# Filler matmuls on TensorE in the attention tail, around the last output projections

A Trainium2 kernel in raw Bass, reviewed for correctness before it was run.

## The reference

~~~python
import numpy as np
import jax
import jax.numpy as jnp
def _softmax(x, axis=-1):
    return jax.nn.softmax(x, axis=axis)
def _gelu(x):
    return jax.nn.gelu(x, approximate=True)
def _silu(x):
    return jax.nn.silu(x)
def _sigmoid(x):
    return jax.nn.sigmoid(x)
def _layernorm(x, axis=-1, eps=1e-05):
    m = jnp.mean(x, axis=axis, keepdims=True)
    v = jnp.var(x, axis=axis, keepdims=True)
    return (x - m) / jnp.sqrt(v + eps)
def _scatter_add(tgt, idx, src, axis=0):
    return tgt.at[idx].add(src)
def _segment_sum(src, seg, n):
    return jax.ops.segment_sum(src, seg, n)
kernel_name = 'mk_decoder_preln_d1_seqx_r8_6743ec'
def setup_inputs(seed: int=0):
    np.random.seed(seed)
    _w = jnp.asarray
    def _rec_inputs():
        import jax
        import jax.numpy as jnp
        _rk = jax.random.key(seed)
        x = 0.0003765 + 1 * jax.random.normal(jax.random.fold_in(_rk, 1), (8, 128, 256), jnp.float32)
        _lenS = 128 - jax.random.randint(jax.random.fold_in(_rk, 7), (8,), 0, max(1, 128 // 4) + 1, jnp.int32)
        _lenS2 = 128 - jax.random.randint(jax.random.fold_in(_rk, 8), (8,), 0, max(1, 128 // 4) + 1, jnp.int32)
        _ctx_2048P = jax.random.normal(jax.random.fold_in(_rk, 11), (8, 16, 256), jnp.float32)
        _ctx_2048c = jax.random.dirichlet(jax.random.fold_in(_rk, 511), 0.3 * jnp.ones((16,), jnp.float32), (8, 128))
        _ctx_2048t = jnp.einsum('bsk,bkd->bsd', _ctx_2048c, _ctx_2048P)
        _ctx_2048t = _ctx_2048t * jax.lax.rsqrt(jnp.mean(jnp.square(_ctx_2048t)) + 1e-12) * 0.953939
        ctx_2048 = -0.000292821 + 1.00034 * (_ctx_2048t + 0.3 * jax.random.normal(jax.random.fold_in(_rk, 611), (8, 128, 256), jnp.float32))
        return (x, ctx_2048)
    x, ctx_2048 = _rec_inputs()
    def _L0_attn_setup():
        import jax, jax.numpy as jnp
        import numpy as np
        HEADS = 16
        key = jax.random.key(seed)
        ks = jax.random.split(key, 5)
        B, T, D = (2, 256, 256)
        s = 0.02
        return {'x': jax.random.normal(ks[0], (B, T, D), dtype=jnp.float32), 'Wq': jax.random.normal(ks[1], (D, D), dtype=jnp.float32) * s, 'Wk': jax.random.normal(ks[2], (D, D), dtype=jnp.float32) * s, 'Wv': jax.random.normal(ks[3], (D, D), dtype=jnp.float32) * s, 'Wo': jax.random.normal(ks[4], (D, D), dtype=jnp.float32) * s}
    _L0_attn_all = _L0_attn_setup()
    _L0_attn_in = {k: v for k, v in _L0_attn_all.items() if k in ('Wq', 'Wk', 'Wv', 'Wo')}
    del _L0_attn_all
    def _L0_xattn_setup():
        import jax, jax.numpy as jnp
        import numpy as np
        key = jax.random.key(seed)
        k1, k2, k3, k4, k5 = jax.random.split(key, 5)
        B, D_MODEL, L = (2, 128, 256)
        HEAD_DIM = 8
        H = D_MODEL // HEAD_DIM
        return {'k': jax.random.normal(k1, (B, D_MODEL, L), dtype=jnp.float32), 'v': jax.random.normal(k2, (B, D_MODEL, L), dtype=jnp.float32), 'q': jax.random.normal(k3, (B, D_MODEL, L), dtype=jnp.float32), 'ssm_kernel': jax.random.normal(k4, (H, L), dtype=jnp.float32), 'D': jax.random.normal(k5, (H,), dtype=jnp.float32), 'head_dim': HEAD_DIM}
    _L0_xattn_all = _L0_xattn_setup()
    _L0_xattn_in = {k: v for k, v in _L0_xattn_all.items() if k in ('ssm_kernel', 'D')}
    del _L0_xattn_all
    def _L0_ffn_setup():
        import jax, jax.numpy as jnp
        import numpy as np
        BLOCK_SIZE = 32
        HIDDEN_SIZE = 256
        MLP_DIM = 2048
        NVFP4_LUT = jnp.array([0.0, 0.5, 1.0, 1.5, 2.0, 3.0, 4.0, 6.0, 0.0, -0.5, -1.0, -1.5, -2.0, -3.0, -4.0, -6.0], dtype=jnp.float32)
        def dequant_nvfp4(W_packed, scales, block=BLOCK_SIZE):
            N = W_packed.shape[0]
            low = W_packed & 15
            high = W_packed >> 4 & 15
            idx = jnp.stack([low, high], axis=-1).reshape(N, -1)
            vals = NVFP4_LUT[idx]
            K = vals.shape[1]
            vals = vals.reshape(N, K // block, block) * scales[:, :, None]
            return vals.reshape(N, K)
        key = jax.random.key(seed)
        ks = jax.random.split(key, 7)
        x = jax.random.normal(ks[0], (4, 32, HIDDEN_SIZE), dtype=jnp.float32)
        gate_W_packed = jax.random.randint(ks[1], (MLP_DIM, HIDDEN_SIZE // 2), 0, 32, dtype=jnp.int32)
        gate_scales = jax.random.uniform(ks[2], (MLP_DIM, HIDDEN_SIZE // BLOCK_SIZE), dtype=jnp.float32) * 0.1 + 0.001
        up_W_packed = jax.random.randint(ks[3], (MLP_DIM, HIDDEN_SIZE // 2), 0, 32, dtype=jnp.int32)
        up_scales = jax.random.uniform(ks[4], (MLP_DIM, HIDDEN_SIZE // BLOCK_SIZE), dtype=jnp.float32) * 0.1 + 0.001
        down_W_packed = jax.random.randint(ks[5], (HIDDEN_SIZE, MLP_DIM // 2), 0, 32, dtype=jnp.int32)
        down_scales = jax.random.uniform(ks[6], (HIDDEN_SIZE, MLP_DIM // BLOCK_SIZE), dtype=jnp.float32) * 0.1 + 0.001
        return {'x': x, 'gate_W_packed': gate_W_packed, 'gate_scales': gate_scales, 'up_W_packed': up_W_packed, 'up_scales': up_scales, 'down_W_packed': down_W_packed, 'down_scales': down_scales}
    _L0_ffn_all = _L0_ffn_setup()
    _L0_ffn_in = {k: v for k, v in _L0_ffn_all.items() if k in ('gate_W_packed', 'gate_scales', 'up_W_packed', 'up_scales', 'down_W_packed', 'down_scales')}
    del _L0_ffn_all
    return {'x': x, 'ctx_2048': ctx_2048, 'L0_attn_Wq': _L0_attn_in['Wq'], 'L0_attn_Wk': _L0_attn_in['Wk'], 'L0_attn_Wv': _L0_attn_in['Wv'], 'L0_attn_Wo': _L0_attn_in['Wo'], 'L0_xattn_ssm_kernel': _L0_xattn_in['ssm_kernel'], 'L0_xattn_D': _L0_xattn_in['D'], 'L0_ffn_gate_W_packed': _L0_ffn_in['gate_W_packed'], 'L0_ffn_gate_scales': _L0_ffn_in['gate_scales'], 'L0_ffn_up_W_packed': _L0_ffn_in['up_W_packed'], 'L0_ffn_up_scales': _L0_ffn_in['up_scales'], 'L0_ffn_down_W_packed': _L0_ffn_in['down_W_packed'], 'L0_ffn_down_scales': _L0_ffn_in['down_scales']}
def reference(x, ctx_2048, L0_attn_Wq, L0_attn_Wk, L0_attn_Wv, L0_attn_Wo, L0_xattn_ssm_kernel, L0_xattn_D, L0_ffn_gate_W_packed, L0_ffn_gate_scales, L0_ffn_up_W_packed, L0_ffn_up_scales, L0_ffn_down_W_packed, L0_ffn_down_scales):
    import jax
    import jax.numpy as jnp
    def _L0_attn_ref(x, Wq, Wk, Wv, Wo):
        import jax, jax.numpy as jnp
        import numpy as np
        HEADS = 16
        B, T, _ = x.shape
        H = HEADS
        Dh = Wq.shape[1] // H
        q = (x @ Wq).reshape(B, T, H, Dh)
        k = (x @ Wk).reshape(B, T, H, Dh)
        v = (x @ Wv).reshape(B, T, H, Dh)
        scores = jnp.einsum('bthd,bshd->bhts', q, k)
        mask = jnp.tril(jnp.ones((T, T), dtype=scores.dtype))
        scores = scores * mask
        attn = jax.nn.softmax(scores / T ** 0.5, axis=-1)
        out = jnp.einsum('bhts,bshd->bthd', attn, v).reshape(B, T, H * Dh)
        return out @ Wo
    def _L0_xattn_ref(k, v, q, ssm_kernel, D, head_dim):
        import jax, jax.numpy as jnp
        import numpy as np
        B, HD, L = k.shape
        H = HD // head_dim
        fft_size = 2 * L
        k_ = k.reshape(B, H, head_dim, L)
        v_ = v.reshape(B, H, head_dim, L)
        q_ = q.reshape(B, H, head_dim, L)
        kv = jnp.einsum('bhil,bhjl->bijhl', k_, v_)
        kv_f = jnp.fft.rfft(kv, n=fft_size)
        kernel_f = jnp.fft.rfft(ssm_kernel, n=fft_size)
        y = jnp.fft.irfft(kv_f * kernel_f, n=fft_size)[..., :L]
        out = y + kv * D[None, None, None, :, None]
        out = jnp.einsum('bijhl,bhil->bjhl', out, q_)
        out = jnp.transpose(out, (0, 2, 1, 3)).reshape(B, H * head_dim, L)
        return out.astype(k.dtype)
    def _L0_ffn_ref(x, gate_W_packed, gate_scales, up_W_packed, up_scales, down_W_packed, down_scales):
        import jax, jax.numpy as jnp
        import numpy as np
        BLOCK_SIZE = 32
        HIDDEN_SIZE = 256
        MLP_DIM = 2048
        NVFP4_LUT = jnp.array([0.0, 0.5, 1.0, 1.5, 2.0, 3.0, 4.0, 6.0, 0.0, -0.5, -1.0, -1.5, -2.0, -3.0, -4.0, -6.0], dtype=jnp.float32)
        def dequant_nvfp4(W_packed, scales, block=BLOCK_SIZE):
            N = W_packed.shape[0]
            low = W_packed & 15
            high = W_packed >> 4 & 15
            idx = jnp.stack([low, high], axis=-1).reshape(N, -1)
            vals = NVFP4_LUT[idx]
            K = vals.shape[1]
            vals = vals.reshape(N, K // block, block) * scales[:, :, None]
            return vals.reshape(N, K)
        B, S, H = x.shape
        xt = x.reshape(B * S, H)
        Wg = dequant_nvfp4(gate_W_packed, gate_scales)
        Wu = dequant_nvfp4(up_W_packed, up_scales)
        Wd = dequant_nvfp4(down_W_packed, down_scales)
        gate = jnp.einsum('th,nh->tn', xt, Wg)
        up = jnp.einsum('th,nh->tn', xt, Wu)
        gelu = jnp.tanh(0.7978845608028654 * (gate + 0.044715 * gate ** 3)) * gate * 0.5 + gate * 0.5
        inter = gelu * up
        out = jnp.einsum('tn,hn->th', inter, Wd)
        return out.reshape(B, S, H)
    x = x + _L0_attn_ref(_layernorm(x, axis=-1), L0_attn_Wq, L0_attn_Wk, L0_attn_Wv, L0_attn_Wo)
    x = x + _L0_xattn_ref(ctx_2048, ctx_2048, _layernorm(x, axis=-1), L0_xattn_ssm_kernel, L0_xattn_D, 8)
    x = x + _L0_ffn_ref(_layernorm(x, axis=-1), L0_ffn_gate_W_packed, L0_ffn_gate_scales, L0_ffn_up_W_packed, L0_ffn_up_scales, L0_ffn_down_W_packed, L0_ffn_down_scales)
    return x
_drawn_inputs = setup_inputs
def setup_inputs(seed=0):
    import zlib
    import numpy as np
    out = dict(_drawn_inputs(seed))
    spreads = {}
    factors = {'L0_attn_Wq': 8.0, 'L0_attn_Wk': 8.0, 'L0_attn_Wv': 3.317, 'L0_attn_Wo': 3.328}
    for name, (base, spread) in spreads.items():
        noise = np.random.default_rng([zlib.crc32(name.encode()), seed]).standard_normal(out[name].shape)
        drawn = base * np.exp(spread * noise) if base else spread * noise
        out[name] = jnp.asarray(drawn.astype(out[name].dtype))
    for name, factor in factors.items():
        out[name] = (out[name] * factor).astype(out[name].dtype)
    return out
~~~

## The kernel before

This version passed the check below.

Parts that the change does not touch are left out, as marked.

~~~python
from contextlib import ExitStack
import concourse.bass as bass
from concourse import mybir
F32, F16, BF16, I32 = mybir.dt.float32, mybir.dt.float16, mybir.dt.bfloat16, mybir.dt.int32
F8, U8 = mybir.dt.float8e4, mybir.dt.uint8
ACT = mybir.ActivationFunctionType
ALU = mybir.AluOpType
AX = mybir.AxisListType
P = 128
B = 8
D = 256
CHUNKS = D // P
H = 16
DH = D // H
HD = 8
NPAIR = 5
NSLOT = 8
DIAG = 11
YROW = 52
MLP = 2048
STEPS = MLP // D
UNITS = STEPS * 4
RW = 4
HALF = 512
EPS = 1e-5
SCALE = 1.0 / 128 ** 0.5
NEG = -1.0e30
W_GAIN = 16.0
MAX_GAIN = 8.0
DECODE_GAIN = 2.0 ** 6 * W_GAIN
UP_SCALE = 1.0 / W_GAIN
def build(nc, x_d, ctx_d, wqkv_d, wo_d, ker_d, skip_d, gu_scale_d, down_scale_d, codes_d, out_d):
    scr = nc.dram_tensor("qk_scratch", (2, 2, 2, DH, H, HALF), F16, kind="Internal").ap()
    ctx = ExitStack()
    with ctx:
        def sb(name, shape, dt=F32):
            return ctx.enter_context(nc.sbuf_tensor(name, shape, dt))
        def sem(name):
            return ctx.enter_context(nc.semaphore(name))
        def view(ap, dims, offset=0):
            return bass.AP(ap.tensor, ap.offset + offset, [list(ap.ap[0])] + [list(d) for d in dims])
        X = sb("X", [P, B, D])
        XN = sb("XN", [P, B, D])
# ... lines 44 to 52 left out
        KVR = 4
        KV = arena[:, 3072:5632].rearrange("p (r m n) -> p r m n", r=KVR, m=2)
        T = arena[:, 5632:9728].rearrange("p (h l) -> p h l", h=H)
        Z = arena[:, 0:4096].rearrange("p (r n) -> p r n", r=2)
# ... lines 57 to 59 left out
        SOON = 2
# ... lines 61 to 74 left out
        QK = sb("QK", [P, 2, 2, H // 2, HALF], F16)
        late = QK[:, 0].rearrange("p a b c -> p (a b c)").bitcast(F32)
        VR = 4
        val = late[:, 0:2048].rearrange("p (r t) -> p r t", r=VR)
        IR = 4
# ... lines 80 to 82 left out
        PR = 4
        PT = sb("PT", [P, PR, 4, P])
# ... lines 85 to 96 left out
        R = sb("R", [P, 2, 2 * H, HD])
# ... lines 98 to 108 left out
        em = sb("em", [P, 4, H])
        ident = sb("ident", [P, P])
        anti = sb("anti", [P, P])
        identb = sb("identb", [P, P], BF16)
# ... lines 113 to 121 left out
        psum = ctx.enter_context(nc.psum_tensor("bank", [P, 8, 512], F32))
# ... lines 123 to 171 left out
        CONV_EARLY = 8
        EARLY = 4
        DECODE_AHEAD = 7
        WARM = (18, 4, 6)
        ORDER = ([(j, n, g) for g in range(2) for j in range(EARLY) for n in range(2)]
# ... lines 177 to 274 left out
        def _(pool):
            g_ = nc.gpsimd
            z = [0]
            def own(ins):
                z[0] += 1
                ins.then_inc(s_zero, 1)
                pool.wait_ge(s_zero, z[0])
            own(g_.memset(ident[:, :], 0.0))
            g_.affine_select(out=ident[:, :], in_=ident[:, :], compare_op=ALU.not_equal, fill=1.0, base=0,
                             pattern=[[-1, P]], channel_multiplier=1).then_inc(s_const, 1)
            own(g_.memset(anti[:, :], 0.0))
            g_.affine_select(out=anti[:, :], in_=anti[:, :], compare_op=ALU.not_equal, fill=1.0,
                             base=-(P - 1), pattern=[[1, P]], channel_multiplier=1).then_inc(s_const, 1)
            own(g_.memset(nhalf[:, :], -0.5))
# ... lines 289 to 305 left out
            for m, keep, base in ((above, ALU.is_ge, 0), (below, ALU.is_ge, -1)):
                sign = 1 if m is above else -1
                own(g_.memset(m[:, :], 0.0))
                for rows in half:
                    own(g_.affine_select(out=m[rows, :], in_=m[rows, :], compare_op=keep, fill=NEG, base=base,
                                         pattern=[[-sign, 65]], channel_multiplier=sign))
            own(g_.memset(swapb[:, :], 0.0))
            for base in (-64, 64):
                own(g_.affine_select(out=swapb[:, :], in_=swapb[:, :], compare_op=ALU.not_equal, fill=1.0,
                                     base=base, pattern=[[-1, P]], channel_multiplier=1))
            own(g_.memset(nextb[:, :], 0.0))
            own(g_.memset(prevb[:, :], 0.0))
            for rows in half:
                own(g_.affine_select(out=nextb[rows, 63:P], in_=nextb[rows, 63:P], compare_op=ALU.not_equal, fill=1.0,
                                     base=0, pattern=[[-1, 65]], channel_multiplier=1))
                own(g_.affine_select(out=nextb[rows, 0:63], in_=nextb[rows, 0:63], compare_op=ALU.not_equal, fill=1.0,
                                     base=0, pattern=[[0, 63]], channel_multiplier=1))
                own(g_.affine_select(out=prevb[rows, 0:64], in_=prevb[rows, 0:64], compare_op=ALU.not_equal, fill=1.0,
                                     base=1, pattern=[[-1, 64]], channel_multiplier=1))
                own(g_.affine_select(out=prevb[rows, 64:P], in_=prevb[rows, 64:P], compare_op=ALU.not_equal, fill=1.0,
                                     base=-63, pattern=[[0, 64]], channel_multiplier=1))
            own(g_.memset(identb[:, :], 0.0))
            g_.affine_select(out=identb[:, :], in_=identb[:, :], compare_op=ALU.not_equal, fill=1.0, base=0,
                             pattern=[[-1, P]], channel_multiplier=1).then_inc(s_const, 1)
            def products(h):
# ... lines 331 to 342 left out
            own(g_.memset(later[:, :], 1.0))
            g_.affine_select(out=later[:, :], in_=later[:, :], compare_op=ALU.is_gt, fill=0.0, base=0,
                             pattern=[[-1, P]], channel_multiplier=1).then_inc(s_const, 1)
            own(g_.memset(guard[:, :], 0.0))
            own(g_.affine_select(out=guard[:, :], in_=guard[:, :], compare_op=ALU.not_equal, fill=NEG,
                                 base=-(P - 1), pattern=[[0, 1]], channel_multiplier=1))
            own(g_.memset(identh[:, :], 0.0))
            g_.affine_select(out=identh[:, :], in_=identh[:, :], compare_op=ALU.not_equal, fill=1.0, base=0,
                             pattern=[[-1, P]], channel_multiplier=1).then_inc(s_const, 1)
            def max_pieces(b):
# ... lines 353 to 875 left out
                                 view(Z[:, b % 2], [[NSLOT, H * HD], [1, NSLOT]], 1024 * half),
                                 AX.X, ALU.add).then_inc(s_r, 1)
            def gate_up(u):
                ve.wait_ge(s_gel, u + 1)
                ve.wait_ge(s_u, u + 1)
                v_.scalar_tensor_tensor(out=val[:, u % VR], in0=bank[2 * (u % 2) + 1][:, :], scalar=UP_SCALE,
                                        in1=val[:, u % VR], op0=ALU.mult, op1=ALU.mult).then_inc(s_act, 1)
            def act_lo(u):
                ve.wait_ge(s_ih, u + 1)
                if u >= IR:
                    ve.wait_ge(s_down, u - IR + 1)
                v_.tensor_tensor(il[:, u % IR], val[:, u % VR], ih[:, u % IR], ALU.subtract).then_inc(s_ilv, 1)
            def stats_ffn(b):
                ve.wait_ge(s_rt, b + 1)
                v_.tensor_tensor(X[:, b, :], X[:, b, :], bank[6][:, 0:D], ALU.add).then_inc(s_x2, 1)
                ve.wait_ge(s_x2, b + 1)
                ln_stats(2, b)
            def stats_cross(b):
                ve.wait_ge(s_x1, b + 1)
                ln_stats(1, b)
            def ffn_lo(b):
                ve.wait_ge(s_yth, b + 1)
                v_.tensor_tensor(xTl[:, :, P * b:P * b + P],
                                 bank[7][:, 0:D].rearrange("p (c t) -> p c t", c=2),
                                 xTh[:, :, P * b:P * b + P], ALU.subtract).then_inc(s_ytl, 1)
            def decode_codes(j):
                codes_split(j)
                codes_join(j)
            skip_tap(0)
            skip_tap(1)
            x_lo(2)
            x_lo(3)
            skip_tap(2)
            q_lo(0, 2)
            skip_tap(3)
            skip_tap(4)
            skip_tap(5)
            products(0)
            skip_tap(6)
            q_lo(0, 3)
            skip_tap(7)
            q_lo(1, 0)
            q_lo(1, 1)
            products(1)
            q_lo(1, 2)
            q_lo(1, 3)
            skip_tap(8)
            skip_tap(9)
            skip_tap(10)
            products(2)
            skip_tap(11)
            skip_tap(12)
            products(3)
            products(4)
            products(5)
            skip_tap(13)
            products(6)
            products(7)
            products(8)
            pair_max(0, 0)
            products(9)
            pair_max(0, 1)
            products(10)
            decode_codes(0)
            products(11)
            pair_max(1, 0)
            products(12)
            pair_max(1, 1)
            pair_max(2, 0)
            products(13)
            pair_max(2, 1)
            products(14)
            w_lo(0)
            skip_tap(14)
            products(15)
            pair_max(3, 0)
            skip_tap(15)
            decode_codes(1)
            pair_max(3, 1)
            pair_max(4, 0)
            normalise(0)
            pair_max(4, 1)
            pair_max(5, 0)
            w_lo(1)
            stats_cross(0)
            normalise(1)
            decode_codes(2)
            pair_max(5, 1)
            stats_cross(1)
            normalise(2)
            pair_max(6, 0)
            sum_slots(0, 0)
            pair_max(6, 1)
            stats_cross(2)
            sum_slots(0, 1)
            normalise(3)
            stats_ffn(0)
            pair_max(7, 0)
            sum_slots(1, 0)
            pair_max(7, 1)
            sum_slots(1, 1)
            stats_cross(3)
            normalise(4)
            stats_ffn(1)
            ffn_lo(0)
            sum_slots(2, 0)
            w_lo(2)
            normalise(5)
            sum_slots(2, 1)
            stats_cross(4)
            stats_ffn(2)
            sum_slots(3, 0)
            ffn_lo(1)
            normalise(6)
            sum_slots(3, 1)
            normalise(7)
            ffn_lo(2)
            stats_ffn(3)
            stats_cross(5)
            stats_cross(6)
            decode_codes(3)
            ffn_lo(3)
            stats_cross(7)
            sum_slots(4, 0)
            sum_slots(4, 1)
            gate_up(0)
            sum_slots(5, 0)
            stats_ffn(4)
            gate_up(1)
            w_lo(3)
            sum_slots(5, 1)
            gate_up(2)
            act_lo(0)
            act_lo(1)
            gate_up(3)
            gate_up(4)
            act_lo(2)
            sum_slots(6, 0)
            sum_slots(6, 1)
            stats_ffn(5)
            sum_slots(7, 0)
            stats_ffn(6)
            act_lo(3)
            ffn_lo(4)
            sum_slots(7, 1)
            gate_up(5)
            stats_ffn(7)
            ffn_lo(5)
            act_lo(4)
            act_lo(5)
            ffn_lo(6)
            gate_up(6)
            ffn_lo(7)
            gate_up(7)
            act_lo(6)
            for u in range(2 * EARLY, UNITS):
                for j in late_decode(u, 0):
                    codes_split(j)
                for j in late_decode(u, 1):
                    codes_join(j)
                for j in late_decode(u, 4):
                    w_lo(j)
                gate_up(u)
            ve.wait_ge(s_ih, UNITS)
            v_.tensor_tensor(il[:, (UNITS - 1) % IR], val[:, (UNITS - 1) % VR], ih[:, (UNITS - 1) % IR],
                             ALU.subtract).then_inc(s_il_last, 1)
            for b in range(B):
                if b in (0, 4, 6):
                    ve.wait_ge(s_down, UNITS - 1 + b // 4 + b // 6)
                v_.scalar_tensor_tensor(out=XN[:, b, :], in0=bank[4 + b // 2][:, D * (b % 2):D * (b % 2) + D],
                                        scalar=1.0 / W_GAIN, in1=X[:, b, :],
                                        op0=ALU.mult, op1=ALU.add).then_inc(s_fin, 1)
        @block.tensor
        def _(pe):
            t_ = nc.tensor
            mmul = t_.matmul
            pe.wait_ge(s_const, 1)
            def keep_busy(n):
                for _ in range(n):
                    mmul(bank[7][:, 0:P], ident[:, :], ident[:, :], start=True, stop=True)
            def transpose_x(g):
                for pr in range(2 * g, 2 * g + 2):
                    if g == 0:
                        keep_busy(WARM[pr])
                    for b in (2 * pr, 2 * pr + 1):
                        pe.wait_ge(s_xn[0], b + 1)
                        if pr >= 2 and b % 2 == 0:
                            pe.wait_ge(s_xtl, pr - 1)
                        for c in range(2):
                            last = t_.transpose(bank[pr % 2][:, 256 * (b % 2) + P * c:256 * (b % 2) + P * c + P],
                                                XN[:, b, P * c:P * c + P], ident[:, :])
                    last.then_inc(s_xt, 1)
            def three(out, ah, al, bh, bl, chunks):
                n = 0
                for c in chunks:
                    for a, w in ((ah, bh), (ah, bl), (al, bh)):
                        ins = mmul(out, a(c), w(c), start=(n == 0), stop=(n == 3 * len(chunks) - 1))
                        n += 1
                return ins
            def project_qk(g):
                pe.wait_ge(s_xtl, 2 * g + 2)
                for n in range(4):
                    if g:
                        pe.wait_ge(s_qkl, n + 1)
                    k, m = n // 2, n % 2
                    pe.wait_ge(s_wl, k + 1)
                    three(bank[2 + n][:, :],
                          lambda c: wqkvh[:, c, k, P * m:P * m + P], lambda c: wqkvl[:, c, k, P * m:P * m + P],
                          lambda c: xTh[:, c, HALF * g:HALF * g + HALF], lambda c: xTl[:, c, HALF * g:HALF * g + HALF],
                          range(2)).then_inc(s_qk, 1)
            def project_v(g):
                for b in range(4 * g, 4 * g + 4):
                    if b == 0:
                        pe.wait_ge(s_wl, 3)
                    if b >= 2:
                        pe.wait_ge(s_vs, b - 1)
                    three(bank[6 + b % 2][:, 0:D],
                          lambda c: xTh[:, c, P * b:P * b + P], lambda c: xTl[:, c, P * b:P * b + P],
                          lambda c: wqkvh[:, c, 2, :], lambda c: wqkvl[:, c, 2, :], range(2)).then_inc(s_v, 1)
            transpose_x(0)
            keep_busy(WARM[2])
            project_qk(0)
            transpose_x(1)
            project_v(0)
            project_qk(1)
            project_v(1)
            pe.wait_ge(s_qkl, 8)
            reader = {6: (s_vs, B), 7: (s_vs, B)}
            def take(n, last_reader, count):
                pe.wait_ge(*reader[n])
                reader[n] = (last_reader, count)
            def convolve(h, lc):
                if h >= CONV_EARLY:
                    take(6 + lc, s_ys[lc], 2 * h + 2)
                elif h >= 2:
                    pe.wait_ge(s_ys[lc], 2 * (h - 1))
                out = conv_bank(h, lc)[:, 0:320]
                if lc == 0:
                    pe.wait_ge(s_tdiag, h + 1)
                    pe.wait_ge(s_kv[0], h + 1)
                    mmul(out, T[:, h, 0:P], KV[:, h % KVR, 0, :], start=True, stop=True).then_inc(s_y[0], 1)
                else:
                    mmul(out, T[:, h, P:2 * P], KV[:, h % KVR, 0, :], start=True, stop=False)
                    pe.wait_ge(s_kv[1], h + 1)
                    mmul(out, T[:, h, 0:P], KV[:, h % KVR, 1, :], start=False, stop=True).then_inc(s_y[1], 1)
            def causal(banks, transposed):
                half = [slice(0, 64), slice(64, P)]
                for k in range(2):
                    for par in range(2):
                        rows = half[par]
                        if transposed:
                            pick = (identb if par else swapb) if k == 0 else prevb
                            m, cut, first = (below, 1, 64) if k == 0 else (below, 0, 0)
                        else:
                            pick = (swapb if par else identb) if k == 0 else nextb
                            m, cut, first = (above, 0, 0) if k == 0 else (above, 1, 64)
                        mmul(view(banks[par][:, :], [[P, 4], [1, 64]], first), pick[rows, :],
                             view(m[rows, cut:cut + 64], [[0, 4], [1, 64]]),
                             start=(k == 0), stop=False, skip_group_check=True)
            def scores(b, p):
                n = 2 * b + p
                if n == 0:
                    pe.wait_ge(s_xtl, 4)
                    pe.wait_ge(s_const, 5)
                else:
                    pe.wait_ge(s_max, n)
                causal(bank[0:2], False)
                for j in range(4):
                    for par in range(2):
                        pair = 4 * p + j
                        rows = slice(64 * par, 64 * par + 48)
                        last = mmul(bank[par][:, P * j:P * j + P], QK[rows, b // 4, 0, pair, P * (b % 4):P * (b % 4) + P],
                                    QK[rows, b // 4, 1, pair, P * (b % 4):P * (b % 4) + P], start=False, stop=(j == 3),
                                    skip_group_check=True)
                last.then_inc(s_s, 1)
            def scores_t(b, p):
                n = 2 * b + p
                if n == 0:
                    for lc in range(2):
                        pe.wait_ge(s_ys[lc], 2 * CONV_EARLY)
                    pe.wait_ge(s_minus, 64)
                else:
                    pe.wait_ge(s_exp, n)
                causal(bank[2:4], True)
                for j in range(4):
                    pair = 4 * p + j
                    for par in range(2):
                        rows = slice(64 * par, 64 * par + 50)
                        last = mmul(bank[2 + par][:, P * j:P * j + P], QK[rows, b // 4, 1, pair, P * (b % 4):P * (b % 4) + P],
                                    QK[rows, b // 4, 0, pair, P * (b % 4):P * (b % 4) + P], start=False, stop=(j == 3),
                                    skip_group_check=True)
                last.then_inc(s_stt, 1)
            def attend(b, g):
                n = 4 * b + g
                pe.wait_ge(s_exp, n // 2 + 1)
                if g == 0:
                    if b == 0:
                        pe.wait_ge(s_vs, B)
                        pe.wait_ge(s_const, 7)
                    if b >= 2:
                        pe.wait_ge(s_och, 4 * (b - 2) + 2)
                for j in range(4):
                    last = mmul(bank[4 + b % 2][32 * j:32 * j + DH + 1, P * g:P * g + P], vaug[:, b, 4 * g + j, :],
                                PT[:, n % PR, j, :], start=True, stop=True)
                last.then_inc(s_pv, 1)
            def gate_and_up(u):
                j, nib, g = ORDER[u]
                if u == 0:
                    pe.wait_ge(s_max, 2 * B)
                    pe.wait_ge(s_exp, 2 * B)
                if (j, nib) == (0, 0):
                    pe.wait_ge(s_ytl, 4 * g + 4)
                pe.wait_ge(s_ffl, j + 1)
                for w, (out, signal) in enumerate(((bank[2 * (u % 2)], s_g), (bank[2 * (u % 2) + 1], s_u))):
                    if u >= 2:
                        pe.wait_ge(s_gel if w == 0 else s_act, u - 1)
                    col = slice(256 * w + P * nib, 256 * w + P * nib + P)
                    three(out[:, :],
                          lambda c: Wh[j % RW][:, c, col], lambda c: Wl[j % RW][:, c, col],
                          lambda c: xTh[:, c, HALF * g:HALF * g + HALF],
                          lambda c: xTl[:, c, HALF * g:HALF * g + HALF], range(2)).then_inc(signal, 1)
            def down(u):
                j, nib, g = ORDER[u]
                if (j, nib) == (0, 0):
                    if g == 0:
                        pe.wait_ge(s_och, 4 * B)
                    else:
                        pe.wait_ge(s_x1, B)
                        pe.wait_ge(s_qx, B)
                        pe.wait_ge(s_ytl, B)
                if u < UNITS - 1:
                    pe.wait_ge(*lo_done(u))
                else:
                    pe.wait_ge(s_il_last, 1)
                for tt in range(4):
                    b = 4 * g + tt
                    out = bank[4 + b // 2][:, D * (b % 2):D * (b % 2) + D]
                    t = slice(P * tt, P * tt + P)
                    for n, (a, w) in enumerate(((ih, Wh), (ih, Wl), (il, Wh))):
                        last = mmul(out, a[:, u % IR, t], w[j % RW][:, nib, 512:768],
                                    start=((j, nib) == (0, 0) and tt % 2 == 0 and n == 0),
                                    stop=((j, nib) == (STEPS - 1, 1) and n == 2),
                                    skip_group_check=True)
                    if tt == 3 or tt == 1 and u == UNITS - 1:
                        last.then_inc(s_down, 1)
            def row_scores(b, p):
                if p == 0 and b % 4 == 0:
                    for k in range(2):
                        pe.wait_ge(s_pack[b // 4][k], 64)
                scores(b, p)
            def key_scores(b, p):
                if p == 0:
                    pe.wait_ge(s_rows[b % 2], 32 * (b // 2 + 1))
                scores_t(b, p)
            def add_cross(b):
                take(6, s_x2, b + 1)
                pe.wait_ge(s_r, 2 * b + 2)
                for c in range(2):
                    last = t_.transpose(bank[6][:, P * c:P * c + P],
                                        R[:, b % 2, H * c:H * c + H, :].rearrange("p h i -> p (h i)"), ident[:, :])
                last.then_inc(s_rt, 1)
            def turn_heads(b):
                take(7, s_ott, b + 1)
                pe.wait_ge(s_och, 4 * b + 4)
                for c in range(2):
                    last = t_.transpose(bank[7][:, P * c:P * c + P], o_sb[:, b % 2, P * c:P * c + P],
                                        ident[:, :])
                last.then_inc(s_ot, 1)
            def turn_max(b):
                take(7, s_mt, b + 1)
                pe.wait_ge(s_mch, b + 1)
                mmul(bank[7][0:2 * H, 0:P], mp[:, b % 2, :], identh[:, :], start=True, stop=True).then_inc(s_mpt, 1)
            def turn_query(b):
                take(6, s_qx, b + 1)
                pe.wait_ge(s_xn[1], b + 1)
                for c in range(2):
                    last = t_.transpose(bank[6][:, P * c:P * c + P], XN[:, b, P * c:P * c + P], ident[:, :])
                last.then_inc(s_qt, 1)
            def turn_values(b):
                pe.wait_ge(s_pvs, b + 1)
                for g in range(4):
                    last = t_.transpose(bank[4 + b % 2][:, P * g:P * g + P], pvs[:, b % 2, P * g:P * g + P],
                                        ident[:, :])
                last.then_inc(s_tok, 1)
                take(6, s_och, 4 * b + 1)
                mmul(bank[6][:, 0:272], later[:, :], vaug[:, b, :, :],
                     start=True, stop=True).then_inc(s_suf, 1)
            def project_out(b):
                take(7, s_x1, b + 1)
                pe.wait_ge(s_ott, b + 1)
                if b == 0:
                    pe.wait_ge(s_w[3], 16)
                mmul(bank[7][:, 0:D], ident[:, :], X[:, b, :], start=True, stop=False)
                for c in range(2):
                    last = mmul(bank[7][:, 0:D], oT[:, b % 2, c, :], wo[:, c, :], start=False, stop=(c == 1))
                last.then_inc(s_proj, 1)
            def turn_ffn(b):
                take(7, s_ytl, b + 1)
                pe.wait_ge(s_xn[2], b + 1)
                for c in range(2):
                    last = t_.transpose(bank[7][:, P * c:P * c + P], XN[:, b, c::2], ident[:, :])
                last.then_inc(s_yt, 1)
            convolve(0, 0)
            convolve(0, 1)
            convolve(1, 0)
            convolve(1, 1)
            convolve(2, 0)
            convolve(2, 1)
            convolve(3, 0)
            convolve(3, 1)
            convolve(4, 0)
            convolve(4, 1)
            convolve(5, 0)
            convolve(5, 1)
            row_scores(0, 0)
            convolve(6, 0)
            convolve(6, 1)
            row_scores(0, 1)
            convolve(7, 0)
            convolve(7, 1)
            convolve(8, 0)
            convolve(8, 1)
            row_scores(1, 0)
            convolve(9, 0)
            turn_max(0)
            convolve(9, 1)
            convolve(10, 0)
            row_scores(1, 1)
            convolve(10, 1)
            convolve(11, 0)
            row_scores(2, 0)
            convolve(11, 1)
            convolve(12, 0)
            turn_max(1)
            row_scores(2, 1)
            convolve(12, 1)
            key_scores(0, 0)
            row_scores(3, 0)
            convolve(13, 0)
            key_scores(0, 1)
            convolve(13, 1)
            convolve(14, 0)
            attend(0, 0)
            attend(0, 1)
            attend(0, 2)
            attend(0, 3)
            convolve(14, 1)
            key_scores(1, 0)
            row_scores(3, 1)
            convolve(15, 0)
            convolve(15, 1)
            row_scores(4, 0)
            turn_values(0)
            key_scores(1, 1)
            turn_max(2)
            row_scores(4, 1)
            attend(1, 0)
            attend(1, 1)
            turn_max(3)
            attend(1, 2)
            turn_heads(0)
            row_scores(5, 0)
            project_out(0)
            attend(1, 3)
            key_scores(2, 0)
            turn_values(1)
            key_scores(2, 1)
            attend(2, 0)
            row_scores(5, 1)
            attend(2, 1)
            turn_heads(1)
            attend(2, 2)
            turn_query(0)
            attend(2, 3)
            project_out(1)
            key_scores(3, 0)
            turn_values(2)
            attend(3, 0)
            turn_max(4)
            key_scores(3, 1)
            row_scores(6, 0)
            attend(3, 1)
            attend(3, 2)
            attend(3, 3)
            turn_heads(2)
            row_scores(6, 1)
            key_scores(4, 0)
            turn_query(1)
            project_out(2)
            key_scores(4, 1)
            attend(4, 0)
            turn_max(5)
            turn_values(3)
            row_scores(7, 0)
            attend(4, 1)
            add_cross(0)
            attend(4, 2)
            turn_heads(3)
            key_scores(5, 0)
            attend(4, 3)
            project_out(3)
            turn_query(2)
            row_scores(7, 1)
            turn_max(6)
            key_scores(5, 1)
            attend(5, 0)
            attend(5, 1)
            turn_values(4)
            turn_max(7)
            attend(5, 2)
            key_scores(6, 0)
            add_cross(1)
            attend(5, 3)
            turn_ffn(0)
            attend(6, 0)
            attend(6, 1)
            turn_heads(4)
            key_scores(6, 1)
            turn_values(5)
            project_out(4)
            turn_query(3)
            key_scores(7, 0)
            attend(6, 2)
            attend(6, 3)
            add_cross(2)
            attend(7, 0)
            attend(7, 1)
            key_scores(7, 1)
            turn_heads(5)
            turn_values(6)
            turn_ffn(1)
            attend(7, 2)
            attend(7, 3)
            turn_query(4)
            project_out(5)
            turn_values(7)
            turn_heads(6)
            add_cross(3)
            turn_ffn(2)
            project_out(6)
            turn_heads(7)
            project_out(7)
            turn_ffn(3)
            turn_query(5)
            gate_and_up(0)
            turn_query(6)
            gate_and_up(1)
            add_cross(4)
            gate_and_up(2)
            gate_and_up(3)
            turn_query(7)
            gate_and_up(4)
            add_cross(5)
            down(0)
            gate_and_up(5)
            down(1)
            turn_ffn(4)
            add_cross(6)
            down(2)
            gate_and_up(6)
            down(3)
            turn_ffn(5)
            add_cross(7)
            gate_and_up(7)
            turn_ffn(6)
            down(4)
            turn_ffn(7)
            down(5)
            for u in range(2 * EARLY, UNITS):
                gate_and_up(u)
                down(u - 2)
            down(UNITS - 2)
            down(UNITS - 1)
def kernel(x, ctx_2048, L0_attn_Wq, L0_attn_Wk, L0_attn_Wv, L0_attn_Wo, L0_xattn_ssm_kernel, L0_xattn_D,
           L0_ffn_gate_W_packed, L0_ffn_gate_scales, L0_ffn_up_W_packed, L0_ffn_up_scales,
           L0_ffn_down_W_packed, L0_ffn_down_scales):
    import numpy as np
    import concourse.bacc as bacc
    from concourse.bass_utils import run_bass_kernel_spmd
    def arr(a):
        return np.asarray(a)
    def regroup(a, axis):
        a = arr(a)
        a = np.moveaxis(a, axis, 0)
        a = a.reshape(2, 4, 2, DH, D).transpose(0, 2, 1, 3, 4).reshape(D, D)
        return np.moveaxis(a, 0, axis)
    keys = arr(ctx_2048).transpose(2, 0, 1).reshape(2, P, B, H, HD)[:, ::-1]
    keys = np.concatenate([keys, keys[..., :4]], axis=-1)
    def dims_first(a):
        return arr(a).reshape(D, 2, H // 2, DH).transpose(0, 1, 3, 2).reshape(D, D)
    wqkv = np.stack([dims_first(L0_attn_Wq), dims_first(L0_attn_Wk), regroup(L0_attn_Wv, 1)])
    wo = regroup(L0_attn_Wo, 0)
    kernel_rows = np.zeros((H, 384), np.float32)
    kernel_rows[:, 128:] = arr(L0_xattn_ssm_kernel)
    def by_step(rows):
        k = rows.shape[1]
        return rows.reshape(STEPS, P, 2, k).transpose(0, 3, 2, 1).reshape(STEPS, k, 2 * P)
    down_codes = arr(L0_ffn_down_W_packed).T.reshape(STEPS, P, D)
    codes = np.concatenate([by_step(arr(L0_ffn_gate_W_packed)), by_step(arr(L0_ffn_up_W_packed)), down_codes],
                           axis=2)
    gu_scale = np.concatenate([by_step(arr(L0_ffn_gate_scales)), by_step(arr(L0_ffn_up_scales))], axis=2)
    down_scale = arr(L0_ffn_down_scales).T
    nc = bacc.Bacc("TRN2", target_bir_lowering=False, num_devices=1, dynamic_dma_scratch_size=1024)
    named = [("x", arr(x)), ("ctx", keys), ("wqkv", wqkv), ("wo", wo), ("ker", kernel_rows),
             ("skip", arr(L0_xattn_D)), ("gu_scale", gu_scale), ("down_scale", down_scale), ("codes", codes)]
    arrays, args = {}, []
    for name, a in named:
        a = np.ascontiguousarray(a)
        arrays[f"in_{name}"] = a
        args.append(nc.dram_tensor(f"in_{name}", a.shape, mybir.dt.from_np(a.dtype), kind="ExternalInput").ap())
    out = nc.dram_tensor("out", (B, P, D), F32, kind="ExternalOutput").ap()
    build(nc, *args, out)
    r = run_bass_kernel_spmd(nc, [arrays], core_ids=[0])
    return r.results[0]["out"]
~~~

## The change

The change keeps TensorE active through the waits late in the attention phase, so that its clock does not fall back before the feed-forward matmuls start. A helper `fill(n)` issues identity matmuls into columns 384:512 of bank 7, which no live result uses at that point. Eleven of them are placed around `project_out(5)`, `project_out(6)` and `turn_heads(7)`, where the engine would otherwise idle on another engine's semaphore.

~~~diff
--- before.py
+++ after.py
@@ -1052,8 +1052,11 @@
             pe.wait_ge(s_const, 1)
             def keep_busy(n):
                 for _ in range(n):
                     mmul(bank[7][:, 0:P], ident[:, :], ident[:, :], start=True, stop=True)
+            def fill(n):
+                for _ in range(n):
+                    mmul(bank[7][:, 384:512], ident[:, :], ident[:, :], start=True, stop=True)
             def transpose_x(g):
                 for pr in range(2 * g, 2 * g + 2):
                     if g == 0:
                         keep_busy(WARM[pr])
@@ -1406,14 +1409,17 @@
             turn_ffn(1)
             attend(7, 2)
             attend(7, 3)
             turn_query(4)
+            fill(2)
             project_out(5)
             turn_values(7)
             turn_heads(6)
             add_cross(3)
             turn_ffn(2)
+            fill(7)
             project_out(6)
+            fill(2)
             turn_heads(7)
             project_out(7)
             turn_ffn(3)
             turn_query(5)
~~~

## The check

The check is the build for the chip, then a run in the instruction-level simulator with its race detector on. The run must end, and the outputs must be finite and agree with the reference within bounds. The ways it can end:

A. it passes
B. a data race: two accesses to the same memory (SBUF, PSUM or DRAM) that nothing orders, a PSUM bank conflict among them
C. a semaphore race: a wait that different increments can meet, or an increment or clear that is not ordered with a wait and can change what the wait sees
D. deadlock or hang: instructions wait on each other for ever, whether the build finds the cycle, the simulator stops, or the run times out
E. NaN or inf turns up in an output or on the way
F. wrong values: finite, but they differ from the reference by more than the check allows
G. a read of memory that was never written or still holds another tile's data, or an access out of bounds
H. the build refuses the kernel: no space, an operand or instruction that the hardware rules do not allow, or a check of the builder such as low-precision accumulation
I. the chip stops the program with an error

## The review, before the run

The change adds `fill`, which issues `mmul(bank[7][:, 384:512], ident[:, :], ident[:, :], start=True, stop=True)` with no wait and no increment. It is called three times.

**Semaphores and progress.** `fill` neither increments nor waits, so every count stays as it was. The `reader` dictionary is unchanged too. A new deadlock or semaphore race has no source here.

**Operands.** `ident` is complete before any use, through `pe.wait_ge(s_const, 1)`. Shapes and dtypes match `keep_busy`, which the passing version already runs. The output is 128 fp32 columns inside one bank.

**Values.** The users of bank 7 at this stage write and read columns 0:256 at most. `start=True` clears the written-bits of the whole bank but not its data. No accumulation group is open: `project_out` ends with `stop=(c == 1)` before a fill follows it, and the transposes do not accumulate. Later `down` covers columns 0:512 of bank 7. Its first matmul for b=6 has `start`, which clears the bank's bits, so b=7 overwrites the identity values left in 384:512.

**PSUM bank 7 ordering.** Every other user of bank 7 in this phase goes through `take(7, ...)`, which waits until the previous result has been read. `fill` skips that, so each site needs its own argument.

- **Site 1, `fill(2)` after `turn_query(4)`.** The last writer of bank 7 is `turn_ffn(1)`, whose read ends with `ffn_lo(1)`, giving s_ytl = 2. The preceding `take(6, s_qx, b + 1)` waits on the reader left by `turn_values(6)`, which is s_och >= 25. That count appears to come from `normalise(6)`, which stands right after `ffn_lo(1)` in the Vector order. `ffn_lo(1)` itself waits for s_yth >= 2. This site is probably ordered transitively, although `normalise` is not shown.
- **Site 2, `fill(7)` right after `turn_ffn(2)`.** The last transpose raises s_yt to 3, which releases the reader that makes xTh. `ffn_lo(2)` then reads `bank[7][:, 0:D]` on Vector after s_yth >= 3. TensorE executes no wait between that increment and the seven fills. The first wait on s_ytl >= 3 is the `take(7, s_x1, b + 1)` inside `project_out(6)`, after the fills. Nothing orders the fills against either read.
- **Site 3, `fill(2)` after `project_out(6)`.** s_proj releases the reader that produces s_x1 = 7 from bank 7. The wait for s_x1 >= 7 is in `turn_heads(7)`, after the fills. This is the same exposure.

At sites 2 and 3 the columns are disjoint (0:256 read, 384:512 written), but the bank and all four quadrants are shared. The Trainium skill's "PSUM — Partial Sum Buffer" page says a TensorE write and a Scalar or Vector access to one bank and quadrant at once is a collision even at disjoint columns. It says to guard by bank, not by address. Site 2 exists to fill the time during which those reads run, so overlap is the intended schedule.

The remaining question is whether the race detector works by bank or by byte. The passing code behaves as if by bank. Banks 6 and 7 have a single holder each, although most users fill only half of them. The final unit of `down` signals at `tt == 1` and `tt == 3`, which are bank boundaries, where a signal per b would release reads earlier. No visible passing code lets TensorE write a bank while another engine reads other columns of it. If the detector compared only bytes, the change would pass, since data and counts are sound.

**Least trust:** `fill(7)` between `turn_ffn(2)` and `project_out(6)`.

Chances: A 0.22, B 0.71, C 0.01, D 0.01, E 0.01, F 0.01, G 0.01, H 0.01, I 0.01.

Forecast: B

## The result

The version failed with a data race.

~~~text
PsumBankConflict: PSUM bank conflict (core 0): Activation READ(bank) and the earlier PE WRITE(bank) both use PSUM bank 7, partitions 0-31, and nothing orders them: the earlier instruction is PE instruction #813 and engine Activation is only synchronized with PE instructions through #806. Two engines may not access one 2048-byte PSUM bank within the same 32-partition quadrant at the same time, reads included and whether or not their bytes overlap (here partitions 0-127 on PE and 0-127 on Activation): the bank is one single-ported RAM per partition and the hardware does not arbitrate. On trn2 the NEFF runs to completion and NRT reports TRAINIUM_NC_ERROR_TYPE_PSUM_COLLISION (NRT_EXEC_COMPLETED_WITH_ERR, code 1004), a colliding read can return corrupted data and a colliding Activation or DVE write is mostly dropped; measured for every pairing of a PE write, an Activation read or write and a DVE read or write in one block, clean across quadrants and across banks. Order the two with a semaphore wait, or put them on different banks. (neuron-cc's scheduler fences such pairs, in a pass concourse does not run; Tile serializes the accesses to each PSUM bank.)
Prior Instruction I-2939 :  PE Matmult out=[dt.float32@bank_set+3968:[[4096, 128], [1, 128]]] in=[dt.float32@ident_set:[[128, 128], [1, 128]], dt.float32@ident_set:[[128, 128], [1, 128]]] start_tensor_calc=True stop_tensor_calc=True tile_size=(128, 128) tile_position=(0, 0) 
Current Instruction I-954 : ACT Activation wait:S[s_yt]>=3 out=[dt.float16@xTh_set+256:[[2048, 128], [1024, 2], [1, 128]]] in=[dt.float32@bank_set+3584:[[4096, 128], [1, 256]], 0, 1, 0] func=ActivationFunctionType.Copy  update:S[s_yth]++1
~~~

## The repair

A later version passed the same check. Against the failing version:

~~~diff
--- before.py
+++ after.py
@@ -1048,20 +1048,21 @@
         @block.tensor
         def _(pe):
             t_ = nc.tensor
             mmul = t_.matmul
             pe.wait_ge(s_const, 1)
             def keep_busy(n):
                 for _ in range(n):
                     mmul(bank[7][:, 0:P], ident[:, :], ident[:, :], start=True, stop=True)
             def fill(n):
+                pe.wait_ge(s_max, 2 * B)
                 for _ in range(n):
-                    mmul(bank[7][:, 384:512], ident[:, :], ident[:, :], start=True, stop=True)
+                    mmul(bank[0][:, 0:P], ident[:, :], ident[:, :], start=True, stop=True)
             def transpose_x(g):
                 for pr in range(2 * g, 2 * g + 2):
                     if g == 0:
                         keep_busy(WARM[pr])
                     for b in (2 * pr, 2 * pr + 1):
                         pe.wait_ge(s_xn[0], b + 1)
                         if pr >= 2 and b % 2 == 0:
                             pe.wait_ge(s_xtl, pr - 1)
                         for c in range(2):
~~~

## Why

**The fault.** The lines at fault are `mmul(bank[7][:, 384:512], ident[:, :], ident[:, :], start=True, stop=True)` in `fill`, with no wait before it, and the call `fill(7)` placed directly after `turn_ffn(2)`. In this phase bank 7 is handed from user to user by `take(7, ...)`, which waits for the previous result to be read before TensorE writes again. `fill` writes the same bank without taking it.

**The order of events.** `turn_ffn(2)` writes two transposes into columns 0:256 of bank 7, and the second raises `s_yt` to 3. TensorE then runs straight into the seven fills, because no wait stands between. Meanwhile the Activation engine is released by `S[s_yt]>=3` and copies those columns to `xTh`. The first TensorE wait that covers the reads of this result is inside `project_out(6)`: its `take(7, s_x1, b + 1)` waits on the holder left by `turn_ffn(2)`, `s_ytl` at 3. That wait comes after the fills.

**How the message follows.**
- The Activation reads `bank_set+3584`, which is 7 × 512, so bank 7, columns 0:256.
- It writes `xTh_set+256`, which is 2 × 128, so b = 2.
- The TensorE write is at `bank_set+3968`, which is 3584 + 384, the columns of `fill`.
- Activation is synchronised through TensorE instruction #806, and the conflicting write is #813. With #806 as the last transpose of `turn_ffn(2)`, the fills are #807 to #813, and #813 is the seventh.

The columns do not overlap. The detector objects because both accesses use one bank and the same quadrants, and nothing orders them.

**What else was exposed.** The Vector read in `ffn_lo(2)` comes after the Activation copy and is no better ordered against the fills. The `fill(2)` after `project_out(6)` has the same shape: `s_proj` releases a reader, and the wait for `s_x1` of 7 comes only in `turn_heads(7)`. The run stopped earlier, so neither conflict was shown (not run). The `fill(2)` after `turn_query(4)` comes first in TensorE order and was not reported. That suggests it was ordered, through `turn_query(4)`'s wait on `s_och` of 25, but the lines needed to prove it are left out.

**The repair.** Two lines work together.
- The output moves to `bank[0][:, 0:P]`, which takes the fills off bank 7 and away from the Activation and Vector reads there.
- `pe.wait_ge(s_max, 2 * B)` makes bank 0 safe. After its first call, `scores` waits for `s_max` of n before it writes banks 0 and 1 again, so `s_max` is the signal that releases them. The last writer, `row_scores(7, 1)`, precedes all three call sites, and its reading makes `s_max` 16.

The next use of bank 0 is `gate_and_up(0)`. It also waits for `s_max` of 16, comes after every fill in TensorE order and begins its group with `start`. No printed line has another engine use bank 0 in between, and the repaired version passed.

This cures the fault; it does not merely silence the check. Moving the output without the wait would leave the first fills unordered by `fill` itself against the last reading of the row scores. Whether other waits would have ordered them is not shown (not run). The change of columns from 384:512 to 0:P has no bearing on the fault.

The evidence does not settle whether the fills keep the TensorE clock up, since no timing is shown.

## On a chip

The fault would do harm on a chip if the accesses overlap in time, which is likely because the fills start as soon as the Activation copy is released. By the Trainium skill's "PSUM — Partial Sum Buffer" page, a TensorE write and a ScalarE read in one bank and quadrant collide even at disjoint columns: the run ends with status 1004 and the read, here the source of `xTh`, can return wrong data. No chip run of this kernel is shown.

## The review in hindsight

The review was right, and its least-trusted place, `fill(7)` between `turn_ffn(2)` and `project_out(6)`, is the one the tool reported. The deciding step was "TensorE executes no wait between that increment and the seven fills", together with placing the first covering wait inside `project_out(6)`, after the fills. It did not stop at the disjoint columns but compared bank and quadrants. It also named the Activation-side read as "the reader that makes xTh", although that code is left out.

Its main doubt was whether the detector works by bank or by byte. It inferred the answer from how the passing code shares banks, and the message confirms it with "whether or not their bytes overlap". Its finding on the third site was not tested by the run, and its "probably ordered" for the first site remains probable only.

## What to carry to other kernels

When work with no useful result is added to an engine, treat its output as a real write: find who holds the PSUM bank at each call site and which wait hands it over. Unused columns of a busy bank are not free space, because collisions go by bank and 32-partition quadrant. Check that the wait that hands the bank over stands before the call in that engine's own order, since a wait inside the next helper comes too late. Prefer a bank whose last reader is already waited for and whose next writer comes later on the same engine and begins with `start`.
